# A change to a kernel

A Trainium2 kernel in Tile for eight cores. Each change is traced through the code before it is run; then its result is given, and at the end why.

## The inputs

From the reference program:

~~~python
kernel_name = 'mk_seq_preln_d1_jaxref_r4_7a8758'
~~~

The reference program's inputs, by name, type and shape, before any split over the cores:

~~~text
L0_attn_x_bld: bfloat16 [2, 2048, 256]
L0_attn_Wq: bfloat16 [256, 16, 64]
L0_attn_Wkv_down: bfloat16 [256, 64]
L0_attn_Wk_up: bfloat16 [64, 16, 64]
L0_attn_Wv_up: bfloat16 [64, 16, 64]
L0_attn_Wout: bfloat16 [16, 64, 256]
L0_ffn_router_W: bfloat16 [2, 256, 6]
L0_ffn_router_b: bfloat16 [2, 6]
L0_ffn_gate_bias: bfloat16 [2, 6]
L0_ffn_exp_Wup: bfloat16 [6, 256, 256]
L0_ffn_exp_bup: bfloat16 [6, 256]
L0_ffn_exp_Wg: bfloat16 [6, 256, 256]
L0_ffn_exp_bg: bfloat16 [6, 256]
L0_ffn_exp_Wdown: bfloat16 [6, 256, 256]
L0_ffn_exp_bdown: bfloat16 [6, 256]
L0_ffn_share_Wup: bfloat16 [256, 512]
L0_ffn_share_bup: bfloat16 [512]
L0_ffn_share_Wg: bfloat16 [256, 256]
L0_ffn_share_bg: bfloat16 [256]
L0_ffn_share_Wdown: bfloat16 [256, 256]
L0_ffn_share_bdown: bfloat16 [256]
L0_ffn_norm_w: bfloat16 [2, 256]
~~~

## The kernel

This version passes the check below.

~~~python
import concourse.bass as bass
from concourse import mybir
BF = mybir.dt.bfloat16
F = mybir.dt.float32
R = mybir.dt.float32r
H = mybir.dt.float16
AF = mybir.ActivationFunctionType
ALU = mybir.AluOpType
AX = mybir.AxisListType
GROUPS = [list(range(8))]
NE = 6
FIT = 128 * 64 - 0.5
ET = mybir.EngineType
def input_shard_spec():
    return {"L0_attn_x_bld": ("core_a", None, None)}
def kernel(tc, ins, outs):
    nc = tc.nc
    A = {k.replace("L0_attn_", "").replace("L0_ffn_", ""): v for k, v in ins.items()}
    out = outs[0]
    x = A["x_bld"]
    pid = nc.partition_id()
    jj = pid % 4
    with (
        tc.manual_schedule(engines={ET.PE, ET.Activation, ET.DVE, ET.Pool}),
        tc.sbuf_pool(name="w", bufs=1) as W,
        tc.sbuf_pool(name="wk", bufs=2) as wk,
        tc.sbuf_pool(name="sm", bufs=4) as sm,
        tc.psum_pool(name="ps_f", bufs=2) as ps_f,
    ):
        with (
            tc.sbuf_pool(name="ap", bufs=1) as AP,
            tc.sbuf_pool(name="pp", bufs=4) as ppool,
            tc.psum_pool(name="ps_s", bufs=2) as ps_s,
            tc.psum_pool(name="ps_o", bufs=2) as ps_o,
        ):
            xT = AP.tile([128, 2, 2048], BF, name="xT")
            xt = AP.tile([128, 16, 256], BF, name="xt")
            xtv = x.rearrange("b (k p) d -> b p k d", p=128)
            wqT = AP.tile([128, 8, 256], BF, name="wqT")
            wkv = AP.tile([128, 2, 64], BF, name="wkv")
            wku = AP.tile([64, 1024], BF, name="wku")
            xo = W.tile([128, 4, 256], BF, name="xo")
            xv = x.rearrange("b (t i f) d -> b i t f d", i=128, f=4)
            def load_rows(c):
                nc.sync.dma_start(out=xt[:, 4 * c:4 * c + 4, :], in_=xtv[0, :, 4 * c:4 * c + 4, :])
            def load_cols(c):
                nc.sync.dma_start_transpose(out=xT[:, :, 512 * c:512 * c + 512], in_=x[0, 512 * c:512 * c + 512, :])
            def load_wq(q):
                nc.sync.dma_start_transpose(out=wqT[:, 4 * q:4 * q + 4, :], in_=A["Wq"].rearrange("d h c -> d (h c)")[:, 512 * q:512 * q + 512])
            idf = W.tile([128, 128], F, name="idf")
            nc.gpsimd.memset(idf[:], 0.0)
            nc.gpsimd.affine_select(out=idf[:], in_=idf[:], compare_op=ALU.not_equal, fill=1.0, base=0, pattern=[[-1, 128]], channel_multiplier=1)
            nc.gpsimd.dma_start(out=xo[:], in_=xv[0, :, :, bass.ds(jj, 1), :].rearrange("i t f d -> i t (f d)"))
            nc.scalar.dma_start(out=xt[:, 0:4, :], in_=xtv[0, :, 0:4, :])
            nc.scalar.dma_start(out=wkv[:], in_=A["Wkv_down"].rearrange("(k p) c -> p k c", p=128))
            nc.scalar.dma_start(out=wku[:], in_=A["Wk_up"].rearrange("c h k -> c (h k)"))
            load_wq(0)
            load_cols(0)
            load_rows(1)
            load_cols(1)
            load_wq(1)
            wvu = AP.tile([64, 1024], BF, name="wvu")
            nc.sync.dma_start(out=wvu[:], in_=A["Wv_up"].rearrange("c h k -> c (h k)"))
            wo = AP.tile([128, 8, 256], BF, name="wo")
            nc.sync.dma_start(out=wo[:], in_=A["Wout"].rearrange("(m a) k o -> (a k) m o", a=2))
            for c in (2, 3):
                load_rows(c)
                load_cols(c)
            wgb = AP.tile([128, 14, 256], BF, name="wgb")
            nc.sync.dma_start(out=wgb[:, 12:14, :], in_=A["share_Wg"].rearrange("(k p) i -> p k i", p=128))
            wupT = AP.tile([128, 2, 1536], BF, name="wupT")
            supT = AP.tile([128, 4, 256], BF, name="supT")
            nc.sync.dma_start_transpose(out=supT[:], in_=A["share_Wup"][:, :])
            ewu = A["exp_Wup"].rearrange("e h i -> (e h) i")
            for c in range(3):
                nc.sync.dma_start(out=wgb[:, 4 * c:4 * c + 4, :], in_=A["exp_Wg"][2 * c:2 * c + 2, :, :].rearrange("e (k p) i -> p (e k) i", p=128))
                nc.sync.dma_start_transpose(out=wupT[:, :, 512 * c:512 * c + 512], in_=ewu[512 * c:512 * c + 512, :])
            rw = AP.tile([128, 2, 2, 6], BF, name="rw")
            nc.sync.dma_start(out=rw[:], in_=A["router_W"].rearrange("j (k p) e -> p j k e", p=128))
            bias_r = AP.tile([30, 128], BF, name="bias_r")
            nc.sync.dma_start(out=bias_r[0:12, :], in_=A["exp_bup"].rearrange("e (f p) -> (e f) p", p=128))
            nc.sync.dma_start(out=bias_r[12:24, :], in_=A["exp_bg"].rearrange("e (f p) -> (e f) p", p=128))
            nc.sync.dma_start(out=bias_r[24:28, :], in_=A["share_bup"].rearrange("(f p) -> f p", p=128))
            nc.sync.dma_start(out=bias_r[28:30, :], in_=A["share_bg"].rearrange("(f p) -> f p", p=128))
            bd = AP.tile([7, 256], BF, name="bd")
            nc.sync.dma_start(out=bd[0:6, :], in_=A["exp_bdown"][:, :])
            nc.sync.dma_start(out=bd[6:7, :], in_=A["share_bdown"].rearrange("(a o) -> a o", a=1))
            rb_b = W.tile([128, 12], BF, name="rb_b")
            nc.sync.dma_start(out=rb_b[:], in_=A["router_b"].rearrange("(a j) e -> a (j e)", a=1).to_broadcast([128, 12]))
            gb_b = W.tile([128, 12], BF, name="gb_b")
            nc.sync.dma_start(out=gb_b[:], in_=A["gate_bias"].rearrange("(a j) e -> a (j e)", a=1).to_broadcast([128, 12]))
            nw = W.tile([128, 512], BF, name="nw")
            nc.sync.dma_start(out=nw[:], in_=A["norm_w"].rearrange("(a j) e -> a (j e)", a=1).to_broadcast([128, 512]))
            wup = W.tile([128, 12, 256], R, name="wup")
            sup = W.tile([128, 2, 512], R, name="sup")
            wgm = W.tile([128, 16, 256], R, name="wgm")
            wd = W.tile([128, 14, 256], R, name="wd")
            def load_ffn(n):
                if n == 0:
                    nc.gpsimd.dma_start(out=sup[:], in_=A["share_Wup"].rearrange("(k p) i -> p k i", p=128))
                elif n == 4:
                    nc.gpsimd.dma_start(out=wd[:, 12:14, :], in_=A["share_Wdown"].rearrange("(k p) i -> p k i", p=128))
                else:
                    dst, nm, e0 = (wup, "exp_Wup", 2 * n - 2) if n < 4 else (wd, "exp_Wdown", 2 * n - 10)
                    nc.gpsimd.dma_start(out=dst[:, 2 * e0:2 * e0 + 4, :], in_=A[nm][e0:e0 + 2, :, :].rearrange("e (k p) i -> p (e k) i", p=128))
            idb = AP.tile([128, 128], BF, name="idb")
            mone = AP.tile([128, 1], F, name="mone")
            nc.vector.memset(mone[:], -1.0)
            ones1 = AP.tile([128, 1], F, name="ones1")
            nc.gpsimd.memset(ones1[:], 1.0)
            idh = W.tile([128, 128], H, name="idh")
            onesm = AP.tile([128, 128], BF, name="onesm")
            zz = AP.tile([128, 512], BF, name="zz")
            nc.vector.memset(zz[:], 0.0)
            nc.vector.memset(onesm[:], 1.0 / 256)
            mhalf = W.tile([128, 8], F, name="mhalf")
            nc.vector.memset(mhalf[:], -0.5)
            bk = AP.tile([128, 8, 128], BF, name="bk")
            nc.vector.memset(bk[:], 0.0)
            nc.vector.tensor_copy(idb[:], idf[:])
            nc.vector.tensor_copy(idh[:], idf[:])
            lat1 = AP.tile([128, 16, 66], H, name="lat1")
            nc.gpsimd.memset(lat1[:, :, 64:66], 1.0)
            tri = AP.tile([128, 32, 4], H, name="tri")
            nc.gpsimd.memset(tri[:], 1.0)
            nc.gpsimd.affine_select(out=tri[:].rearrange("p u f -> p (u f)"), in_=tri[:].rearrange("p u f -> p (u f)"), compare_op=ALU.is_ge, fill=0.0, base=0, pattern=[[1, 128]], channel_multiplier=-1)
            mask = AP.tile([128, 32], H, name="mask")
            nc.gpsimd.tensor_copy(mask[:], tri[:, :, bass.ds(jj, 1)].rearrange("p u f -> p (u f)"))
            pdiag = {}
            for r in (1, 2, 3):
                for k in range(2):
                    pdiag[r, k] = AP.tile([128, 2, 4, 128], H, name=f"pd{r}_{k}")
            bv = AP.tile([128, 8, 128], BF, name="bv")
            def clear(r):
                for k in range(2):
                    nc.gpsimd.memset(pdiag[r, k][:, :, :, 0:32 * r], 0.0)
            clear(1)
            clear(2)
            held_now = [False]
            ready = set()
            holding = {}
            def ff(shape, dt=F):
                held_now[0] = True
                return ps_f.tile(shape, dt, tag="ff", name="ff")
            live = []
            def advance(n=3):
                done = 0
                for g in list(live):
                    if done == n:
                        break
                    if not holding.get(id(g)) and sum(holding.values()) >= 2:
                        continue
                    held_now[0] = False
                    res = next(g, live)
                    done += res != "blocked"
                    if res is live:
                        live.remove(g)
                        holding.pop(id(g), None)
                    else:
                        holding[id(g)] = held_now[0]
            def until(*what):
                while not ready.issuperset(what):
                    advance()
            def need(*what):
                while not ready.issuperset(what):
                    yield "blocked"
            def flush():
                while live:
                    advance()
            def rsqrt(dst, src, mul, eps, n):
                ve = sm.tile([128, 4], F, tag="ve", name="ve")
                nc.vector.tensor_scalar(ve[:, 0:n], src, mul, eps, op0=ALU.mult, op1=ALU.add)
                nc.gpsimd.tensor_tensor(dst, ve[:, 0:n], mhalf[:, 0:n], op=ALU.pow)
            def stats(mv, src):
                st = sm.tile([128, 6], F, tag="st", name="st")
                nc.vector.bn_stats(st[:], src)
                nc.vector.bn_aggr(mv, st[:])
            qT = AP.tile([128, 4, 8, 128], H, name="qT")
            latT = AP.tile([128, 16, 128], H, name="latT")
            M = AP.tile([128, 2, 8, 128], H, name="M")
            wkc = AP.tile([128, 2, 2, 64], H, name="wkc")
            N = W.tile([128, 8, 256], H, name="N")
            mvo = sm.tile([128, 4, 2], F, tag="mvo", bufs=1, name="mvo")
            rso = sm.tile([128, 4], F, tag="rso", bufs=1, name="rso")
            early = [True]
            ffn = [False]
            def copy2(dst, src):
                (nc.scalar.copy if early[0] else nc.vector.tensor_copy)(dst, src)
            def keys(c, rs=None):
                if rs is None:
                    mv = sm.tile([128, 4, 2], F, tag="mvk", name="mv")
                    rs = sm.tile([128, 4], F, tag="rsk", name="rs")
                    for i in range(0, 4, 2):
                        st = [sm.tile([128, 6], F, tag="st", name="st") for _ in range(2)]
                        for k in range(2):
                            nc.vector.bn_stats(st[k][:], xt[:, 4 * c + i + k, :])
                        for k in range(2):
                            nc.vector.bn_aggr(mv[:, i + k, :], st[k][:])
                        if i == 0:
                            yield
                    rsqrt(rs[:], mv[:, :, 1], 1.0, 1e-5, 4)
                    rs = rs[:]
                    yield
                pl = ff([128, 4, 128])
                for i in range(4):
                    kt = 4 * c + i
                    for k in range(2):
                        nc.tensor.matmul(pl[:, i, :], xT[:, k, 128 * kt:128 * kt + 128], wkc[:, k, :, :].rearrange("p d c -> p (d c)"), start=(k == 0), stop=(k == 1))
                yield
                ld = wk.tile([128, 4, 128], H, tag="ld", name="ld")
                nc.vector.tensor_tensor(ld[:], pl[:], rs.unsqueeze(2).to_broadcast([128, 4, 128]), op=ALU.mult)
                nc.gpsimd.tensor_copy(lat1[:, 4 * c:4 * c + 4, 0:64], ld[:, :, 0:64])
                yield
                if not early[0]:
                    yield
                pt = ff([128, 4, 128], H)
                for i in range(4):
                    nc.tensor.transpose(pt[:, i, :], ld[:, i, :], idh[:])
                yield
                copy2(latT[:, 4 * c:4 * c + 4, :], pt[:])
                ready.add(("k", c))
            def q_block(t, mean=None, rstd=None):
                n = {0: 0, 1: 0, 2: 1, 3: 2}[t]
                if mean is None:
                    yield from need("own")
                mean = mvo[:, n, 0:1] if mean is None else mean
                rstd = rso[:, n:n + 1] if rstd is None else rstd
                xn = wk.tile([128, 256], H, tag="xn", name="xn")
                nc.vector.tensor_scalar(xn[:], xo[:, t, :], mean, rstd, op0=ALU.subtract, op1=ALU.mult)
                yield
                if not early[0]:
                    yield
                pt = ff([128, 2, 128], H)
                for k in range(2):
                    nc.tensor.transpose(pt[:, k, :], xn[:, 128 * k:128 * k + 128], idh[:])
                yield
                xnT = wk.tile([128, 2, 128], H, tag="xnT", name="xnT")
                copy2(xnT[:], pt[:])
                yield
                if not early[0]:
                    yield
                for q in range(2):
                    yield from need(("M", q))
                    pq = ff([128, 4, 128])
                    for m in range(4):
                        for k in range(2):
                            nc.tensor.matmul(pq[:, m, :], M[:, k, 4 * q + m, :], xnT[:, k, :], start=(k == 0), stop=(k == 1))
                    yield
                    nc.vector.tensor_copy(qT[:, t, 4 * q:4 * q + 4, :], pq[:])
                    if not early[0]:
                        yield
                    ready.add(("q", t, q))
            def prep_out():
                nc.gpsimd.memset(bv[:], 0.0)
                pv = ff([128, 8, 64], BF)
                for m in range(8):
                    nc.tensor.transpose(pv[:, m, :], wvu[:, 128 * m:128 * m + 128], idb[0:64, 0:64])
                yield
                nc.vector.tensor_copy(bv[0:64, :, 0:64], pv[0:64, :, :])
                nc.vector.tensor_copy(bv[64:128, :, 64:128], pv[64:128, :, :])
                yield
                yield
                for q in range(4):
                    pn = ff([128, 2, 256])
                    for m in range(2):
                        nc.tensor.matmul(pn[:, m, :], bv[:, 2 * q + m, :], wo[:, 2 * q + m, :], start=True, stop=True)
                    yield
                    nc.vector.tensor_copy(N[:, 2 * q:2 * q + 2, :], pn[:])
                    yield
                ready.add("N")
            rwf = W.tile([128, 2, 2, 6], F, name="rwf")
            biasb = AP.tile([128, 30], BF, name="biasb")
            bias = W.tile([128, 30], F, name="bias")
            bgm = W.tile([128, 8, 2], F, name="bgm")
            bdr = W.tile([7, 256], R, name="bdr")
            iota = W.tile([128, 8], F, name="iota")
            def gblk(u):
                return 2 * u if u < 6 else 12
            def bup_col(u):
                return 2 * u if u < 6 else 24 + 2 * (u - 6)
            def prep_ffn():
                nc.vector.tensor_copy(rwf[:], rw[:])
                nc.gpsimd.iota(iota[:], pattern=[[1, 8]], base=0, channel_multiplier=0, allow_small_or_imprecise_dtypes=True)
                pb = ff([128, 30], BF)
                nc.tensor.transpose(pb[:], bias_r[:], idb[0:30, 0:30])
                nc.vector.tensor_copy(bdr[:], bd[:])
                yield
                nc.vector.tensor_copy(biasb[:], pb[:])
                nc.vector.tensor_copy(bias[:], biasb[:])
                yield
                pm = ff([128, 8, 2])
                for u in range(8):
                    for f in range(2):
                        for k in range(2):
                            c = bup_col(u) + k
                            nc.tensor.matmul(pm[:, u, f:f + 1], wgb[:, gblk(u) + k, 128 * f:128 * f + 128], biasb[:, c:c + 1], start=(k == 0), stop=(k == 1))
                    if u == 3:
                        yield
                        held_now[0] = True
                yield
                nc.vector.tensor_tensor(bgm[:, 0:6, :], pm[:, 0:6, :], bias[:, 12:24].rearrange("p (u f) -> p u f", f=2), op=ALU.add)
                nc.vector.tensor_tensor(bgm[:, 6:8, :], pm[:, 6:8, :], bias[:, 28:30].unsqueeze(1).to_broadcast([128, 2, 2]), op=ALU.add)
                ready.add("f")
            def merge(units):
                for u in units:
                    pm = ff([128, 2, 256])
                    for hb in range(2):
                        for k in range(2):
                            lhs = wupT[:, k, 256 * u + 128 * hb:256 * u + 128 * hb + 128] if u < 6 else supT[:, 2 * (u - 6) + k, 128 * hb:128 * hb + 128]
                            nc.tensor.matmul(pm[:, hb, :], lhs, wgb[:, gblk(u) + k, :], start=(k == 0), stop=(k == 1))
                        yield
                        held_now[0] = hb == 0
                    (nc.scalar.copy if ffn[0] else nc.vector.tensor_copy)(wgm[:, 2 * u:2 * u + 2, :], pm[:])
                    yield
                if units[-1] == 3:
                    ready.add("m")
            x2 = W.tile([128, 4, 256], F, name="x2")
            xf = W.tile([128, 4, 256], F, name="xf")
            XF = W.tile([128, 2, 2, 256], F, name="XF")
            XR = W.tile([128, 2, 2, 256], R, name="XR")
            xTf = [XF[:, X] for X in range(2)]
            xTr = [XR[:, X] for X in range(2)]
            OT = [W.tile([128, 8, 128], H, name=f"OT{i}") for i in range(2)]
            def turn(t, key="x"):
                X, tb = divmod(t, 2)
                pt = ff([128, 2, 128])
                for k in range(2):
                    nc.tensor.transpose(pt[:, k, :], xf[:, t, 128 * k:128 * k + 128], idf[:])
                yield
                if ffn[0]:
                    nc.scalar.copy(xTr[X][:, :, 128 * tb:128 * tb + 128], pt[:])
                nc.vector.tensor_copy(xTf[X][:, :, 128 * tb:128 * tb + 128], pt[:])
                if not ffn[0]:
                    nc.gpsimd.tensor_copy(xTr[X][:, :, 128 * tb:128 * tb + 128], xTf[X][:, :, 128 * tb:128 * tb + 128])
                ready.add((key, t))
            steps = []
            for t in (1, 0, 2, 3):
                order = list(range(4 * t + 4))
                for g in range(2):
                    for n, kt in enumerate(order):
                        steps.append((t, g, kt, n == 0, n == len(order) - 1))
            S_of, P_of, O_of = {}, {}, {}
            def scores(i):
                t, g, kt, _, _ = steps[i]
                r = max(kt - 4 * t, 0)
                S = ps_s.tile([128, 2, 512], F, tag="S", name="S")
                for b in range(2):
                    nc.tensor.matmul(S[:, b, 0:4 * (128 - 32 * r)], latT[64 * b:64 * b + 64, kt, :], qT[64 * b:64 * b + 64, t, 4 * g:4 * g + 4, 32 * r:128], start=True, stop=True)
                S_of[i] = S
            def expo(i):
                t, g, kt, _, _ = steps[i]
                r = max(kt - 4 * t, 0)
                w = 128 - 32 * r
                S = S_of.pop(i)
                P = pdiag[r, g] if r else ppool.tile([128, 2, 4, 128], H, tag="P", name="P")
                nc.scalar.activation(P[:, :, :, 32 * r:128], S[:, :, 0:4 * w].rearrange("p b (i q) -> p b i q", q=w), AF.Exp, bias=mone[:])
                if kt >= 4 * t:
                    strip = P[:].rearrange("p b i q -> p (b i) q")[:, :, 32 * r:32 * r + 32]
                    (nc.gpsimd if r < 2 else nc.vector).tensor_tensor(strip, strip, mask[:].unsqueeze(1).to_broadcast([128, 8, 32]), op=ALU.mult)
                P_of[i] = P
            def values(i):
                t, g, kt, first, last = steps[i]
                P = P_of.pop(i)
                for b in range(2):
                    if first:
                        O_of[b] = ps_o.tile([128, 4, 65], F, tag="O", name="O")
                    O = O_of[b]
                    for h in range(4):
                        nc.tensor.matmul(O[:, h, :], P[:, b, h, :], lat1[:, kt, 0:65], start=(first and h == 0), stop=last, skip_group_check=True)
            On_of = {}
            def epilogue(t, g, check=None):
                On_of[t, g] = On = wk.tile([128, 4, 2, 64], H, tag="On", name="On")
                rd = [RD[:, t, 8 * g + 4 * b:8 * g + 4 * b + 4] for b in range(2)]
                if check:
                    for b in range(2):
                        nc.vector.reciprocal(rd[b], O_of[b][:, :, 64])
                    next(check)
                for b in range(2):
                    O = O_of[b]
                    if not check:
                        nc.vector.reciprocal(rd[b], O[:, :, 64])
                    nc.vector.tensor_tensor(On[:, :, b, :], O[:, :, 0:64], rd[b].unsqueeze(2).to_broadcast([128, 4, 64]), op=ALU.mult)
                    if check:
                        next(check, None)
                yield
                if not ffn[0]:
                    yield
                pt = ff([128, 4, 128], H)
                for i in range(4):
                    nc.tensor.transpose(pt[:, i, :], On[:, i, :, :].rearrange("p b c -> p (b c)"), idh[:])
                yield
                nc.vector.tensor_copy(OT[t % 2][:, 4 * g:4 * g + 4, :], pt[:])
                if g == 0:
                    return
                yield
                if not ffn[0]:
                    yield
                yield from need("N")
                pj = ff([128, 256])
                for m in range(8):
                    nc.tensor.matmul(pj[:], OT[t % 2][:, m, :], N[:, m, :], start=(m == 0), stop=(m == 7))
                    if m == 3:
                        yield
                        held_now[0] = True
                yield
                nc.vector.tensor_tensor(x2[:, t, :], pj[:], xo[:, t, :], op=ALU.add)
                mv = sm.tile([128, 2], F, tag="mvf", name="mv")
                rs = sm.tile([128, 1], F, tag="rsf", name="rs")
                stats(mv[:], x2[:, t, :])
                rsqrt(rs[:], mv[:, 1:2], 1.0, 1e-5, 1)
                yield
                yield
                nc.vector.tensor_scalar(xf[:, t, :], x2[:, t, :], mv[:, 0:1], rs[:, 0:1], op0=ALU.subtract, op1=ALU.mult)
                yield
                yield from turn(t)
            RD = W.tile([128, 4, 16], F, name="RD")
            cap = W.tile([128, 4], F, name="cap")
            safe = W.tile([1, 1], mybir.dt.int32, name="safe")
            def caps():
                jv = sm.tile([128, 4], F, tag="jv", bufs=1, name="jv")
                nc.gpsimd.iota(jv[:], pattern=[[1, 4]], base=0, channel_multiplier=0, allow_small_or_imprecise_dtypes=True)
                n1 = sm.tile([128, 4], F, tag="n1", bufs=1, name="n1")
                nc.gpsimd.iota(n1[:], pattern=[[512, 4]], base=0, channel_multiplier=4, allow_small_or_imprecise_dtypes=True)
                jc = sm.tile([128, 1], F, tag="jc", bufs=1, name="jc")
                nc.gpsimd.tensor_copy(jc[:], jv[:, bass.ds(jj, 1)])
                yield
                yield
                nc.vector.tensor_scalar(n1[:], n1[:], jc[:], 1.0 / 128, op0=ALU.add, op1=ALU.add)
                nc.vector.reciprocal(cap[:], n1[:])
                nc.vector.tensor_scalar(cap[:], cap[:], 64.0, None, op0=ALU.mult)
            def check_rows():
                low = sm.tile([128, 4, 16], F, tag="low", bufs=1, name="low")
                nc.vector.tensor_tensor(low[:], RD[:], cap[:].unsqueeze(2).to_broadcast([128, 4, 16]), op=ALU.is_le)
                fit = sm.tile([128, 4, 16], F, tag="fit", bufs=1, name="fit")
                nc.vector.scalar_tensor_tensor(fit[:], RD[:], 1.0 / 46000, low[:], op0=ALU.is_ge, op1=ALU.mult)
                cnt = sm.tile([128, 1], F, tag="cnt", bufs=1, name="cnt")
                nc.vector.tensor_reduce(cnt[:], fit[:].rearrange("p a b -> p (a b)"), axis=AX.X, op=ALU.add)
                yield
                pc = ff([1, 2])
                nc.tensor.matmul(pc[:, 0:1], cnt[:], ones1[:], start=True, stop=True)
                nc.vector.tensor_scalar(safe[:], pc[:, 0:1], FIT, None, op0=ALU.is_ge)
            def exact_attention(pending):
                with tc.sbuf_pool(name="ex", bufs=1) as ex:
                    jv = ex.tile([128, 4], F, name="jv")
                    nc.gpsimd.iota(jv[:], pattern=[[1, 4]], base=0, channel_multiplier=0, allow_small_or_imprecise_dtypes=True)
                    thr = ex.tile([128, 1], F, name="thr")
                    nc.gpsimd.tensor_copy(thr[:], jv[:, bass.ds(jj, 1)])
                    Sm = ex.tile([128, 2048], F, name="Sm")
                    nc.gpsimd.iota(Sm[:], pattern=[[1, 2048]], base=0, channel_multiplier=-4, allow_small_or_imprecise_dtypes=True)
                    kq = ex.tile([128, 2048], H, name="kq")
                    nc.vector.tensor_copy(kq[:], Sm[:])
                    neg = ex.tile([128, 512], BF, name="neg")
                    P = xt[:, :, 0:128].bitcast(H)
                    PT = xt[:, :, 128:256].bitcast(H)
                    Oe = ex.tile([128, 8, 2, 64], H, name="Oe")
                    with tc.For_i(0, 2) as X:
                        with tc.For_i(0, 2) as tb:
                            t = X * 2 + tb
                            with tc.For_i(0, 8) as m:
                                qs = ex.tile([128, 128], H, name="qs")
                                nc.vector.tensor_copy(qs[:], qT[:].rearrange("p t m q -> p (t m) q")[:, bass.ds(t * 8 + m, 1), :].rearrange("p a q -> p (a q)"))
                                for b in range(2):
                                    rows = slice(64 * b, 64 * b + 64)
                                    for hf in range(2):
                                        S = ps_s.tile([128, 2, 512], F, tag="S", name="S")
                                        for c in range(2):
                                            k0 = 8 * hf + 4 * c
                                            nc.tensor.matmul(S[:, c, :], qs[rows, :], latT[rows, k0:k0 + 4, :], start=True, stop=True)
                                        for c in range(2):
                                            at = slice(1024 * hf + 512 * c, 1024 * hf + 512 * c + 512)
                                            nc.vector.tensor_scalar(neg[:], kq[:, at], thr[:], -1.0e30, op0=ALU.is_gt, op1=ALU.mult)
                                            nc.vector.tensor_tensor(Sm[:, at], S[:, c, :], neg[:], op=ALU.add)
                                    mx = sm.tile([128, 1], F, tag="emx", name="mx")
                                    nc.vector.tensor_reduce(mx[:], Sm[:], axis=AX.X, op=ALU.max, negate=True)
                                    den = sm.tile([128, 1], F, tag="eden", name="den")
                                    nc.scalar.activation(P, Sm[:].rearrange("p (k q) -> p k q", q=128), AF.Exp, bias=mx[:], accum_out=den[:])
                                    for hf in range(2):
                                        pt = ff([128, 8, 128], H)
                                        for i in range(8):
                                            nc.tensor.transpose(pt[:, i, :], P[:, 8 * hf + i, :], idh[:])
                                        nc.vector.tensor_copy(PT[:, 8 * hf:8 * hf + 8, :], pt[:])
                                    O = ps_o.tile([128, 4, 65], F, tag="O", name="O")
                                    for kt in range(16):
                                        nc.tensor.matmul(O[:, 0, 0:64], PT[:, kt, :], lat1[:, kt, 0:64], start=(kt == 0), stop=(kt == 15))
                                    rd = sm.tile([128, 1], F, tag="erd", name="rd")
                                    nc.vector.reciprocal(rd[:], den[:])
                                    nc.vector.tensor_scalar(Oe[:, bass.ds(m, 1), b, :].rearrange("p a c -> p (a c)"), O[:, 0, 0:64], rd[:], None, op0=ALU.mult)
                            nc.vector.tensor_scalar(thr[:], thr[:], 512.0, None, op0=ALU.add)
                            for g in range(2):
                                pt = ff([128, 4, 128], H)
                                for i in range(4):
                                    nc.tensor.transpose(pt[:, i, :], Oe[:, 4 * g + i, :, :].rearrange("p b c -> p (b c)"), idh[:])
                                nc.vector.tensor_copy(OT[1][:, 4 * g:4 * g + 4, :], pt[:])
                            pj = ff([128, 256])
                            for m in range(8):
                                nc.tensor.matmul(pj[:], OT[1][:, m, :], N[:, m, :], start=(m == 0), stop=(m == 7))
                            xe = ex.tile([128, 256], F, name="xe")
                            nc.vector.tensor_tensor(xe[:], pj[:], xo[:, bass.ds(t, 1), :].rearrange("p a d -> p (a d)"), op=ALU.add)
                            nc.vector.tensor_copy(x2[:, bass.ds(t, 1), :].rearrange("p a d -> p (a d)"), xe[:])
                            mv = sm.tile([128, 2], F, tag="mvf", name="mv")
                            rs = sm.tile([128, 1], F, tag="rsf", name="rs")
                            stats(mv[:], xe[:])
                            rsqrt(rs[:], mv[:, 1:2], 1.0, 1e-5, 1)
                            nc.vector.tensor_scalar(xe[:], xe[:], mv[:, 0:1], rs[:, 0:1], op0=ALU.subtract, op1=ALU.mult)
                            nc.vector.tensor_copy(xf[:, bass.ds(t, 1), :].rearrange("p a d -> p (a d)"), xe[:])
                            pt = ff([128, 2, 128])
                            for k in range(2):
                                nc.tensor.transpose(pt[:, k, :], xe[:, 128 * k:128 * k + 128], idf[:])
                            for k in range(2):
                                at = bass.ds(X * 512 + tb * 128 + 256 * k, 128)
                                nc.vector.tensor_copy(XF[:].rearrange("p x k q -> p (x k q)")[:, at], pt[:, k, :])
                                nc.vector.tensor_copy(XR[:].rearrange("p x k q -> p (x k q)")[:, at], pt[:, k, :])
                    nc.vector.tensor_copy(pending[:], Oe[:, 4:8])
            w_of = {}
            def gates(j, X):
                if j == 0:
                    yield from need("f", ("x", 2 * X), ("x", 2 * X + 1))
                pg = ff([128, 2, 6])
                for tb in range(2):
                    for k in range(2):
                        nc.tensor.matmul(pg[:, tb, :], xTf[X][:, k, 128 * tb:128 * tb + 128], rwf[:, j, k, :], start=(k == 0), stop=(k == 1))
                yield
                gt = sm.tile([128, 2, 6], F, tag="gt", name="gt")
                nc.vector.tensor_tensor(gt[:], pg[:], rb_b[:, 6 * j:6 * j + 6].unsqueeze(1).to_broadcast([128, 2, 6]), op=ALU.add)
                bi = sm.tile([128, 2, 8], F, tag="bi", name="bi")
                nc.vector.memset(bi[:], -3.0e38)
                nc.vector.tensor_tensor(bi[:, :, 0:6], gt[:], gb_b[:, 6 * j:6 * j + 6].unsqueeze(1).to_broadcast([128, 2, 6]), op=ALU.add)
                mx = sm.tile([128, 2, 8], F, tag="mx", name="mx")
                ix = sm.tile([128, 2, 8], mybir.dt.uint32, tag="ix", name="ix")
                for tb in range(2):
                    nc.vector.max(mx[:, tb, :], bi[:, tb, :])
                    nc.vector.max_index(ix[:, tb, :], mx[:, tb, :], bi[:, tb, :])
                yield
                yield
                ixf = sm.tile([128, 2, 2], F, tag="ixf", name="ixf")
                nc.vector.tensor_copy(ixf[:], ix[:, :, 0:2])
                sel = sm.tile([128, 2, 2, 6], F, tag="sel", name="sel")
                nc.vector.tensor_tensor(sel[:], iota[:, 0:6].unsqueeze(1).unsqueeze(1).to_broadcast([128, 2, 2, 6]), ixf[:].unsqueeze(3).to_broadcast([128, 2, 2, 6]), op=ALU.is_equal)
                on = sm.tile([128, 2, 6], F, tag="on", name="on")
                nc.vector.tensor_tensor(on[:], sel[:, :, 0, :], sel[:, :, 1, :], op=ALU.add)
                sg = sm.tile([128, 2, 6], F, tag="sg", name="sg")
                nc.vector.tensor_tensor(sg[:], gt[:], on[:], op=ALU.mult)
                G = sm.tile([128, 2], F, tag="G", name="G")
                nc.vector.tensor_reduce(G[:], sg[:], axis=AX.X, op=ALU.add)
                df = sm.tile([128, 2, 6], F, tag="df", name="df")
                nc.vector.scalar_tensor_tensor(df[:], G[:].unsqueeze(2).to_broadcast([128, 2, 6]), -0.5, gt[:], op0=ALU.mult, op1=ALU.add)
                yield
                yield
                th = sm.tile([128, 2, 6], F, tag="th", name="th")
                nc.scalar.activation(th[:], df[:], AF.Tanh)
                yield
                yield
                nc.vector.tensor_scalar(th[:], th[:], 0.5, 0.5, op0=ALU.mult, op1=ALU.add)
                w8 = sm.tile([128, 2, 8], F, tag="w8", name="w8")
                nc.vector.memset(w8[:, :, 6:8], 2.0)
                nc.vector.tensor_tensor(w8[:, :, 0:6], th[:], on[:], op=ALU.mult)
                yield
                yield
                yield
                pw = ff([8, 256])
                for tb in range(2):
                    nc.tensor.transpose(pw[:, 128 * tb:128 * tb + 128], w8[:, tb, :], idf[:])
                yield
                wT = sm.tile([8, 256], R, tag="wT", name="wT")
                nc.vector.tensor_copy(wT[:], pw[:])
                wb = wk.tile([128, 6, 256], F, tag="wb", name="wb")
                for e in range(6):
                    nc.sync.dma_start(out=wb[:, e, :], in_=wT[e:e + 1, :].bitcast(F).unsqueeze(1).to_broadcast([1, 128, 256]))
                w_of[j, X] = (wT, wb)
            def run(*gens):
                gens = list(gens)
                while gens:
                    for g in list(gens):
                        if next(g, gens) is gens:
                            gens.remove(g)
            def merge_q(q):
                for k in range(2):
                    pm = ff([128, 4, 128])
                    for m in range(4):
                        nc.tensor.matmul(pm[:, m, :], wqT[:, 4 * q + m, 128 * k:128 * k + 128], bk[:, 4 * q + m, :], start=True, stop=True)
                    yield
                    if k and early[0]:
                        nc.scalar.mul(M[:, k, 4 * q:4 * q + 4, :], pm[:], 0.125)
                    else:
                        nc.vector.tensor_scalar(M[:, k, 4 * q:4 * q + 4, :], pm[:], 0.125, None, op0=ALU.mult)
                ready.add(("M", q))
            warm_ps = ps_s.tile([128, 2, 512], F, tag="S", name="S")
            def warm(n):
                for _ in range(n):
                    nc.tensor.matmul(warm_ps[:, 0, :], zz[:, 0:128], zz[:], start=True, stop=True)
            def many(mv, srcs):
                sts = [sm.tile([128, 6], F, tag="st0", bufs=8, name="st") for _ in srcs]
                for st, src in zip(sts, srcs):
                    nc.vector.bn_stats(st[:], src)
                for i, st in enumerate(sts):
                    nc.vector.bn_aggr(mv[:, i, :], st[:])
            def moments(n, name):
                return (sm.tile([128, n, 2], F, tag="mv" + name, bufs=1, name="mv"), sm.tile([128, n], F, tag="rs" + name, bufs=1, name="rs"))
            mvk, rsk = moments(4, "k0")
            mvo1, rso1 = moments(1, "o1")
            mvk1, rsk1 = moments(4, "k1")
            nc.tensor.addr_align(256, offset=216)
            warm(8)
            many(mvk, [xt[:, i, :] for i in range(4)])
            rsqrt(rsk[:], mvk[:, :, 1], 1.0, 1e-5, 4)
            cm = ff([128, 64])
            for k in range(2):
                nc.tensor.matmul(cm[:], onesm[:], wkv[:, k, :], start=(k == 0), stop=(k == 1))
            pk = ff([128, 8, 64], BF)
            for m in range(8):
                nc.tensor.transpose(pk[:, m, :], wku[:, 128 * m:128 * m + 128], idb[0:64, 0:64])
            warm(2)
            nc.vector.tensor_tensor(wkc[:], wkv[:].unsqueeze(2).to_broadcast([128, 2, 2, 64]), cm[:].unsqueeze(1).unsqueeze(1).to_broadcast([128, 2, 2, 64]), op=ALU.subtract)
            nc.vector.tensor_copy(bk[0:64, :, 0:64], pk[0:64, :, :])
            nc.scalar.copy(bk[64:128, :, 64:128], pk[64:128, :, :])
            many(mvo1, [xo[:, 1, :]])
            rsqrt(rso1[:], mvo1[:, :, 1], 1.0, 1e-5, 1)
            clear(3)
            mg = merge_q(0)
            kg = keys(0, rsk[:])
            qg = q_block(1, mvo1[:, 0, 0:1], rso1[:])
            next(kg)
            next(mg)
            next(qg)
            next(mg)
            next(kg)
            next(qg)
            next(mg, None)
            many(mvk1, [xt[:, 4 + i, :] for i in range(4)])
            rsqrt(rsk1[:], mvk1[:, :, 1], 1.0, 1e-5, 4)
            next(qg)
            next(kg)
            next(qg)
            run(kg)
            next(qg, None)
            early[0] = False
            live.append(qg)
            holding[id(qg)] = False
            mg1 = merge_q(1)
            kg1 = keys(1, rsk1[:])
            live.insert(0, kg1)
            live.append(mg1)
            def own_stats():
                for n, t in enumerate((0, 2, 3)):
                    stats(mvo[:, n, :], xo[:, t, :])
                    yield
                rsqrt(rso[:, 0:3], mvo[:, 0:3, 1], 1.0, 1e-5, 3)
                ready.add("own")
            starts = {1: [own_stats], 4: [lambda: q_block(0)], 6: [prep_out], 12: [lambda: q_block(2)], 16: [lambda: keys(2)],
                      24: [prep_ffn], 30: [lambda: merge([6, 7, 0, 1, 2, 3])], 32: [lambda: q_block(3)], 34: [lambda: keys(3)], 50: [caps]}
            def close(i):
                g = epilogue(*steps[i][0:2])
                next(g)
                return g
            MERGE = 30
            scores(0)
            for i, (t, g, kt, first, last) in enumerate(steps):
                expo(i)
                if i + 1 < len(steps):
                    until(("k", steps[i + 1][2] // 4), ("q", *steps[i + 1][0:2]))
                    scores(i + 1)
                if i > 1:
                    values(i - 2)
                for f in starts.get(i, []):
                    live.insert(len(live) if i == MERGE else max(len(live) - 1, 0) if i > MERGE and "m" not in ready else len(live), f())
                g = None
                if i > 1 and steps[i - 2][4]:
                    g = close(i - 2)
                advance()
                if g is not None:
                    live.insert(0, g)
                if 4 <= i and i % 4 == 0 and i // 4 <= 8:
                    load_ffn(i // 4 - 1)
            values(len(steps) - 2)
            values(len(steps) - 1)
            flush()
            ffn[0] = True
            for _ in merge([4]):
                pass
            last_block = epilogue(3, 1, check_rows())
            next(last_block)
            for _ in merge([5]):
                pass
            live.append(last_block)
            is_safe = nc.values_load(safe[0:1, 0:1], engines=[ET.PE, ET.Activation, ET.DVE, ET.Pool, ET.SP], min_val=0, max_val=1, skip_runtime_bounds_check_because="a comparison wrote it")
            with tc.If(is_safe == 0, preferred_fallthrough_block=False):
                exact_attention(On_of[3, 1])
        with (
            tc.sbuf_pool(name="wf", bufs=2, reuse_waits="tile") as wf,
            tc.psum_pool(name="ps_h", bufs=4, reuse_waits="tile") as ps_h,
            tc.psum_pool(name="ps_g", bufs=2, reuse_waits="tile") as ps_g,
        ):
            aw_of = {0: [], 1: []}
            def new_aw():
                return wf.tile([128, 2, 256], R, tag="aw", bufs=14, name="aw")
            ffn[0] = True
            pending = []
            def unit(j, X, u, post):
                gp = ps_g.tile([128, 2, 256], F, tag="g", name="gp")
                hp = ps_h.tile([128, 2, 256], F, tag="h", name="hp")
                for f in range(2):
                    for k in range(2):
                        nc.tensor.matmul(gp[:, f, :], wgm[:, 2 * u + k, 128 * f:128 * f + 128], xTr[X][:, k, :], start=(k == 0), stop=(k == 1))
                advance()
                for f in range(2):
                    for k in range(2):
                        up = wup[:, 2 * u + k, 128 * f:128 * f + 128] if u < 6 else sup[:, k, 256 * (u - 6) + 128 * f:256 * (u - 6) + 128 * f + 128]
                        nc.tensor.matmul(hp[:, f, :], up, xTr[X][:, k, :], start=(k == 0), stop=(k == 1))
                advance()
                s = wf.tile([128, 2, 256], F, tag="s", bufs=3, name="s")
                for f in range(2):
                    nc.scalar.activation(s[:, f, :], gp[:, f, :], AF.Silu, bias=bgm[:, u, f:f + 1])
                settle()
                def act():
                    a = wf.tile([128, 2, 256], F, tag="a", bufs=8, name="a")
                    bu = bup_col(u)
                    for f in range(2):
                        nc.vector.scalar_tensor_tensor(a[:, f, :], hp[:, f, :], bias[:, bu + f:bu + f + 1], s[:, f, :], op0=ALU.add, op1=ALU.mult)
                    post(a)
                pending.append(act)
            def settle():
                while pending:
                    pending.pop(0)()
            def up(j, X):
                aws = aw_of[X] = []
                held = []
                def weigh():
                    while held and (j, X) in w_of:
                        e, a = held.pop(0)
                        aw = new_aw()
                        nc.gpsimd.tensor_tensor(aw[:], a[:], w_of[j, X][1][:, e, :].unsqueeze(1).to_broadcast([128, 2, 256]), op=ALU.mult)
                        aws.append(aw)
                def shared(a):
                    held.append(a)
                    if len(held) == 2:
                        aw = new_aw()
                        nc.gpsimd.tensor_tensor(aw[:], held.pop()[:], held.pop()[:], op=ALU.add)
                        aws.append(aw)
                def routed(e, a):
                    held.append((e, a))
                    weigh()
                for u in [6, 7, 0, 1, 2, 3, 4, 5]:
                    unit(j, X, u, shared if u > 5 else lambda a, u=u: routed(u, a))
                    yield
                pending.append(weigh)
            def down(j, X, tb):
                wT = w_of[j, X][0]
                t = 2 * X + tb
                c = slice(128 * tb, 128 * tb + 128)
                pd = ps_h.tile([128, 256], F, tag="h", name="pd")
                nc.tensor.matmul(pd[:], wT[0:7, c], bdr[:], start=True, stop=False)
                for n, u in enumerate([6, 0, 1, 2, 3, 4, 5]):
                    if n == 3:
                        advance()
                    for f in range(2):
                        nc.tensor.matmul(pd[:], aw_of[X][n][:, f, c], wd[:, 2 * u + f, :], start=False, stop=(n == 6 and f == 1))
                advance()
                y = wf.tile([128, 256], F, tag="y", name="y")
                nc.vector.tensor_tensor(y[:], pd[:], xf[:, t, :], op=ALU.add)
                sq = wf.tile([128, 256], F, tag="sq", name="sq")
                ss = sm.tile([128, 1], F, tag="ss", name="ss")
                nc.scalar.activation(sq[:], y[:], AF.Square, accum_out=ss[:])
                rs = sm.tile([128, 1], F, tag="rms", name="rs")
                if j:
                    yn = wf.tile([128, 256], F, tag="yn", name="yn")
                    nc.vector.tensor_tensor(yn[:], y[:], nw[:, 256:512], op=ALU.mult)
                    rsqrt(rs[:], ss[:], 1.0 / 256, 1e-6, 1)
                    yo = wf.tile([128, 256], BF, tag="yo", bufs=4, name="yo")
                    nc.vector.scalar_tensor_tensor(yo[:], yn[:], rs[:], x2[:, t, :], op0=ALU.mult, op1=ALU.add)
                    return yo
                rsqrt(rs[:], ss[:], 1.0 / 256, 1e-6, 1)
                nc.vector.scalar_tensor_tensor(xf[:, t, :], y[:], rs[:], nw[:, 0:256], op0=ALU.mult, op1=ALU.mult)
                advance()
            def later(n, gen):
                for _ in range(n):
                    yield
                yield from gen
            def both(X):
                yield from need(("y", 2 * X), ("y", 2 * X + 1))
                yield from gates(1, X)
            until("m", "f", ("x", 0), ("x", 1))
            live.insert(0, gates(0, 0))
            live.append(gates(0, 1))
            for _ in up(0, 0):
                pass
            until(("x", 2), ("x", 3))
            for _ in up(0, 1):
                pass
            settle()
            flush()
            settle()
            for t in range(4):
                down(0, t // 2, t % 2)
                live.append(later(3, turn(t, "y")))
                if t == 1:
                    live.append(both(0))
            live.append(both(1))
            until(("y", 0), ("y", 1))
            for _ in up(1, 0):
                pass
            until(("y", 2), ("y", 3))
            every = wf.tile([128, 4, 8, 256], BF, name="every", bufs=1)
            with tc.collective(replica_groups=GROUPS, shared_outs=[every[:, t] for t in range(4)], sems=4) as cc:
                for _ in up(1, 1):
                    pass
                settle()
                flush()
                settle()
                ov = out.rearrange("b (t i j) d -> t i b j d", i=128, j=4)
                for t in range(4):
                    yo = down(1, t // 2, t % 2)
                    cc.remote_dma_broadcast_einops(every[:, t], yo[:], remote_sem=cc.sems[t], repeat="R p f -> S p R f")
                for t in range(4):
                    cc.wait_inc(cc.sems[t], 16, acquire=[every[:, t]])
                    for b in range(2):
                        nc.sync.dma_start(out=ov[t, :, b], in_=every[:, t, 4 * b:4 * b + 4, :])
~~~

## The check

Each version is built for the chip and then run in the instruction-level simulator with its race detector on. The run must end, and the outputs must be finite and agree with the reference within bounds. A version can fail by a data race, a semaphore race, a deadlock, NaN or inf, wrong values, a read of memory that it has not written, or a refusal by the build. The simulator fills memory that was never written with NaN and refuses most reads of bytes that still belong to an earlier tile. Tile gives a tile its slot at its first write; tiles of one tag take their slots in the order in which the code first writes them, while other ready work may be reordered; a deadlock over slots is found when the kernel is built. The race detector takes semaphore waits and drains, with what follows from them, as order. Queue order serves between TensorE's matmuls and transposes, except in the row-tile case below; on another engine it does not order a compute instruction's write after an earlier compute instruction's read, whatever the distance. It also counts as data races, when nothing orders them, two engines on one PSUM bank and 32-partition quadrant, reads included; two matmuls from different row tiles of one tiling mode into one bank and quadrant; and two Pool instructions in which different Q7 cores both read or both write the same 16 partitions, the cores being counted from each operand's start partition. A wait on an engine's compute instruction covers its earlier compute instructions. Most reads of SBUF or PSUM bytes last written under another tensor's name are refused, padding included.

## Change 1, to the kernel above

~~~diff
--- before.py
+++ after.py
@@ -272,7 +272,7 @@
             biasb = AP.tile([128, 30], BF, name="biasb")
             bias = W.tile([128, 30], F, name="bias")
             bgm = W.tile([128, 8, 2], F, name="bgm")
-            bdr = W.tile([7, 256], R, name="bdr")
+            bdr = [W.tile([7, 256], d, name="bdr") for d in (R, H)]
             iota = W.tile([128, 8], F, name="iota")
             def gblk(u):
                 return 2 * u if u < 6 else 12
@@ -283,7 +283,8 @@
                 nc.gpsimd.iota(iota[:], pattern=[[1, 8]], base=0, channel_multiplier=0, allow_small_or_imprecise_dtypes=True)
                 pb = ff([128, 30], BF)
                 nc.tensor.transpose(pb[:], bias_r[:], idb[0:30, 0:30])
-                nc.vector.tensor_copy(bdr[:], bd[:])
+                nc.vector.tensor_copy(bdr[0][:], bd[:])
+                nc.vector.tensor_copy(bdr[1][:], bd[:])
                 yield
                 nc.vector.tensor_copy(biasb[:], pb[:])
                 nc.vector.tensor_copy(bias[:], biasb[:])
@@ -512,7 +513,7 @@
                                 nc.vector.tensor_copy(XR[:].rearrange("p x k q -> p (x k q)")[:, at], pt[:, k, :])
                     nc.vector.tensor_copy(pending[:], Oe[:, 4:8])
             w_of = {}
-            def gates(j, X):
+            def gates(j, X, again=False):
                 if j == 0:
                     yield from need("f", ("x", 2 * X), ("x", 2 * X + 1))
                 pg = ff([128, 2, 6])
@@ -561,11 +562,14 @@
                 for tb in range(2):
                     nc.tensor.transpose(pw[:, 128 * tb:128 * tb + 128], w8[:, tb, :], idf[:])
                 yield
-                wT = sm.tile([8, 256], R, tag="wT", name="wT")
+                if again:
+                    wT, wb = w_of[j, X]
+                else:
+                    wT = sm.tile([8, 256], H if j else R, tag=f"wT{j}", bufs=2, name="wT")
+                    wb = (wf if j else wk).tile([128, 6, 256], H if j else F, tag=f"wb{j}", name="wb")
                 nc.vector.tensor_copy(wT[:], pw[:])
-                wb = wk.tile([128, 6, 256], F, tag="wb", name="wb")
                 for e in range(6):
-                    nc.sync.dma_start(out=wb[:, e, :], in_=wT[e:e + 1, :].bitcast(F).unsqueeze(1).to_broadcast([1, 128, 256]))
+                    nc.sync.dma_start(out=wb[:, e, :], in_=(wT[e:e + 1, :] if j else wT[e:e + 1, :].bitcast(F)).unsqueeze(1).to_broadcast([1, 128, 256]))
                 w_of[j, X] = (wT, wb)
             def run(*gens):
                 gens = list(gens)
@@ -647,7 +651,7 @@
                 rsqrt(rso[:, 0:3], mvo[:, 0:3, 1], 1.0, 1e-5, 3)
                 ready.add("own")
             starts = {1: [own_stats], 4: [lambda: q_block(0)], 6: [prep_out], 12: [lambda: q_block(2)], 16: [lambda: keys(2)],
-                      24: [prep_ffn], 30: [lambda: merge([6, 7, 0, 1, 2, 3])], 32: [lambda: q_block(3)], 34: [lambda: keys(3)], 50: [caps]}
+                      24: [prep_ffn], 30: [lambda: merge([6, 7, 0, 1, 2, 3])], 32: [lambda: q_block(3)], 34: [lambda: keys(3)], 46: [caps], 50: [lambda: gates(0, 0)]}
             def close(i):
                 g = epilogue(*steps[i][0:2])
                 next(g)
@@ -685,6 +689,8 @@
             is_safe = nc.values_load(safe[0:1, 0:1], engines=[ET.PE, ET.Activation, ET.DVE, ET.Pool, ET.SP], min_val=0, max_val=1, skip_runtime_bounds_check_because="a comparison wrote it")
             with tc.If(is_safe == 0, preferred_fallthrough_block=False):
                 exact_attention(On_of[3, 1])
+                for _ in gates(0, 0, True):
+                    pass
         with (
             tc.sbuf_pool(name="wf", bufs=2, reuse_waits="tile") as wf,
             tc.psum_pool(name="ps_h", bufs=4, reuse_waits="tile") as ps_h,
@@ -728,7 +734,7 @@
                     while held and (j, X) in w_of:
                         e, a = held.pop(0)
                         aw = new_aw()
-                        nc.gpsimd.tensor_tensor(aw[:], a[:], w_of[j, X][1][:, e, :].unsqueeze(1).to_broadcast([128, 2, 256]), op=ALU.mult)
+                        (nc.vector if (j, X) == (1, 1) and e > 3 else nc.gpsimd).tensor_tensor(aw[:], a[:], w_of[j, X][1][:, e, :].unsqueeze(1).to_broadcast([128, 2, 256]), op=ALU.mult)
                         aws.append(aw)
                 def shared(a):
                     held.append(a)
@@ -748,7 +754,7 @@
                 t = 2 * X + tb
                 c = slice(128 * tb, 128 * tb + 128)
                 pd = ps_h.tile([128, 256], F, tag="h", name="pd")
-                nc.tensor.matmul(pd[:], wT[0:7, c], bdr[:], start=True, stop=False)
+                nc.tensor.matmul(pd[:], wT[0:7, c], bdr[j][:], start=True, stop=False)
                 for n, u in enumerate([6, 0, 1, 2, 3, 4, 5]):
                     if n == 3:
                         advance()
@@ -779,7 +785,6 @@
                 yield from need(("y", 2 * X), ("y", 2 * X + 1))
                 yield from gates(1, X)
             until("m", "f", ("x", 0), ("x", 1))
-            live.insert(0, gates(0, 0))
             live.append(gates(0, 1))
             for _ in up(0, 0):
                 pass
~~~

### Trace

1. Hunks in order.
 - `bdr` becomes a list of two `W.tile([7, 256], d, name="bdr")`, dtypes R and H; pool `W` has `bufs=1`.
 - `prep_ffn` writes `bdr[0]` and then `bdr[1]` from `bd` on the Vector engine.
 - `gates` gains `again`; `wT` gets tag `wT{j}` (bufs=2), `wb` gets tag `wb{j}` in `wk` (j=0, F) or `wf` (j=1, H). The six broadcast DMAs drop the bitcast for j=1.
 - `starts`: `caps` moves from step 50 to 46, and `gates(0, 0)` starts at 50.
 - `gates(0, 0, True)` is run inside the `If`.
 - In `weigh`, experts 4 and 5 of `(1, 1)` go to the Vector engine.
 - `down` uses `bdr[j]`.
 - The later `live.insert(0, gates(0, 0))` is removed.

2. First `bdr`. Line: `bdr = [W.tile([7, 256], d, name="bdr") for d in (R, H)]`. No `tag=` is passed, so the tag is the default, which follows the tile's name. The kernel is written around that: in the same one-buffer pool `OT` is made with `name=f"OT{i}"`, and `pdiag` in `AP` with `name=f"pd{r}_{k}"`, each needing tiles that live together. Here both names are the literal `"bdr"`. Question: do two live tiles then share one slot? Tiles of one tag share `bufs` slots, sized to the largest, and `W` has `bufs=1`. There is one slot of 1024 bytes per partition for two tiles.

3. When is that slot taken and given back? Writes in code order: `nc.vector.tensor_copy(bdr[0][:], bd[:])`, then `nc.vector.tensor_copy(bdr[1][:], bd[:])`. The first write gives `bdr[0]` the slot. The second needs a slot and must wait until `bdr[0]` is released, which depends on all accessors of `bdr[0]`.

 The readers of `bdr[0]` are `nc.tensor.matmul(pd[:], wT[0:7, c], bdr[j][:], start=True, stop=False)` with j=0, in `for t in range(4): down(0, t // 2, t % 2)`. These are four matmuls, traced after the whole attention phase. The last is `down(0, 1, 1)`.

4. Can these matmuls run before the second copy? `prep_ffn` enters at step 24 of the attention steps. The Vector engine is under `tc.manual_schedule`, so its instructions keep the written order. The second copy sits ahead of `nc.vector.tensor_copy(biasb[:], pb[:])`, the `bias` copy and the `bgm` adds. It also sits ahead of the `x2`, `xf` and `xTf` writes of blocks whose epilogues come later.

 `down(0, 0, 0)` reads `wT`, written by `nc.vector.tensor_copy(wT[:], pw[:])` in `gates(0, 0)`, which waits for `"f"`, set at the end of `prep_ffn`. So matmul needs `wT`, `wT` needs a Vector copy behind the second `bdr` copy, and that copy needs the matmul's release. The cycle does not even depend on the queue alone: `wT` follows from the gate values and from `bgm`'s stage in trace order. Releasing the slot early is impossible since `bdr[0]` is still read by the j=0 `down`.

5. Correction to step 4's last remark: data dependence from `wT` to `bgm` is not present; `"f"` is a build-time ordering flag. The cycle rests on the Vector engine's kept order alone, and that suffices, because the `wT` copy is behind `bdr[1]`'s copy on that same engine. The finding is a slot deadlock.

6. `gates(0, 0)` at step 50. `yield from need("f", ("x", 0), ("x", 1))` yields "blocked" until those blocks are done; t=1 and t=0 come first in `for t in (1, 0, 2, 3)`, and `flush()` drains `live`. For j=0 the expression `(wf if j else wk)` never evaluates `wf`, which is not yet bound then. For j=1 `wf` is open. No fault here.

7. The `again` pass. `wT, wb = w_of[j, X]` takes the tiles made by the first pass, since `flush()` precedes the `If`. The rewritten `wT` and `wb` have earlier DMA readers and writers, and Tile tracks those. Its `XF` input is rewritten by `exact_attention` under the same name. `need` returns at once as all keys are in `ready`. Nothing opens up.

8. Tags and space. `wT0` is 2 × 1024 bytes and `wT1` 2 × 512, below the old 4 × 1024. `wb0` keeps 2 × 6144 in `wk`; `wb1` adds 2 × 3072 in `wf`, which opens after the large `AP` pool has closed. Two tiles per tag, one for each X, match `bufs=2`. Growth is small.

9. Dtypes. For j=1 the first matmul of `pd` is `wT` H by `bdr[1]` H, both 16-bit, and later ones are R by R; each matmul accumulates in fp32 in PSUM, so mixing across instructions of one group is sound. The broadcast DMA has H at both ends, so no cast on the sync queue, which the Trainium skill allows only on GpSimd. The weights are at most 1, plus the constant 2.0, within fp16.

10. `weigh` on Vector. `aw[:]` R, `a[:]` F and the H `wb` are all SBUF tensors starting at partition 0, so the two-quadrant hazard does not arise. `aws` is appended in the same order. `caps` at 46 still writes `cap` before `check_rows` reads it.

11. Weighing: steps 6 to 10 close. The one fault is certain on every schedule: two simultaneously needed tiles under tag `bdr` in a one-slot pool, the second written before the first's last readers. A deadlock over slots, found when the kernel is built, is the forecast.

Verdict before the run: it deadlocks (chance of passing: 4 in 100).

### Result

The version deadlocked.

~~~text
concourse.bass_interp.DeadlockException: Deadlock detected!
Tile bdr_232 (needed by I-934, InstTensorCopy from kernel.py::287) is waiting for a slot of tag 'bdr' (without tag= or offset=, a tile's tag is its name) of pool 'w' (bufs=1); all of that tag's slots are held by bdr_231.
If the tiles on a line above must be live at the same time, raise bufs= for their tag or give some of them another tag.
Core 0, ins I-950, InstTensorCopy from kernel.py::289 deadlocked waiting for instruction I-934, InstTensorCopy from kernel.py::287 to start in instruction I-950
Core 0, ins I-951, InstTensorCopy from kernel.py::290 deadlocked waiting for instruction I-950, InstTensorCopy from kernel.py::289 to complete in instruction I-951
Core 0, ins I-970, InstTensorScalarPtr from kernel.py::414 deadlocked waiting for instruction I-951, InstTensorCopy from kernel.py::290 to start in instruction I-970
Core 0, ins I-972, InstMatmult from kernel.py::297 deadlocked waiting for instruction I-950, InstTensorCopy from kernel.py::289 to complete in instruction I-972
Core 0, ins I-973, InstMatmult from kernel.py::297 deadlocked waiting for instruction I-950, InstTensorCopy from kernel.py::289 to complete in instruction I-973
Core 0, ins I-973, InstMatmult from kernel.py::297 deadlocked waiting for instruction I-972, InstMatmult from kernel.py::297 to start in instruction I-973
Core 0, ins I-974, InstMatmult from kernel.py::297 deadlocked waiting for instruction I-973, InstMatmult from kernel.py::297 to start in instruction I-974
Core 0, ins I-975, InstMatmult from kernel.py::297 deadlocked waiting for instruction I-973, InstMatmult 
~~~

## Trying a fix

Step 3 of the trace found this: `bdr_231` is `bdr[0]`, `bdr_232` is `bdr[1]`, and I-934 at line 287 is the second copy, waiting for the one slot of tag `bdr` in pool `w`. Distinct names, as `OT` has, supply distinct tags.

~~~diff
--- before.py
+++ after.py
@@ -273,5 +273,5 @@
             bias = W.tile([128, 30], F, name="bias")
             bgm = W.tile([128, 8, 2], F, name="bgm")
-            bdr = [W.tile([7, 256], d, name="bdr") for d in (R, H)]
+            bdr = [W.tile([7, 256], d, name=f"bdr{i}") for i, d in enumerate((R, H))]
             iota = W.tile([128, 8], F, name="iota")
             def gblk(u):
~~~

Each copy then takes a slot of its own, so I-934 waits for no release. Pool `w` grows by 512 bytes per partition, while the two `wT` tags take 3072 bytes in place of 4096, so the attention phase needs 512 bytes less than the passing kernel. The main risk is a fault that the deadlock hid, in the second `gates` pass inside the `If` or the mixed-dtype group of `pd`; both read as sound. Chance of passing: 85 in 100.

The patched version passed the check.

The pass confirms that a tag of its own for each `bdr` tile cures the fault for the check, and that no second fault showed on the arms that ran. Nothing printed shows the `is_safe == 0` arm taken, so the second `gates` pass is built but not proven, and the patched version was not run on a chip. The patch adds no order, gives up no part of the change and costs 512 bytes per partition.

## Why change 1 failed

The message states the deciding rule: "without tag= or offset=, a tile's tag is its name". A pool with `bufs=1` keeps one slot for each tag whose tiles pass no `bufs=` of their own, and a tile frees it only after its last accessor.

Before the change, the line made a single tile of that name, read by the `down` calls of both j, so nothing competed for its slot.

On a chip. The build stops while the instructions are being ordered, so no program exists and nothing reaches a chip.

The trace in hindsight. Steps 2 to 4 decided it: one literal name, one slot, and readers of `bdr[0]` behind the second copy.

Step 4 is false in "The cycle does not even depend on the queue alone: `wT` follows from the gate values and from `bgm`'s stage"; `gates` reads no `bgm`, and step 5 corrects that.

The pass of the patched version bears out steps 6, 8, 9 and 10 for the simulator. Step 7's second pass was built there too, but it runs only where `is_safe == 0`, and nothing printed shows that arm taken. The trace named no second fault, and the run showed none.

To carry over. When one tile in a `bufs=1` pool becomes several that live together, give them separate names or tags, or raise `bufs=` for the tag they share. If they share one slot, check whether any reader of the first tile needs, directly or through other instructions, something that comes after the second tile's first write. Here the readers are matmuls on TensorE, and they need the `wT` copy, which the Vector engine keeps behind the second `bdr` copy.
